# A change to a kernel

A Trainium2 kernel in Tile for eight cores. Each change is traced through the code before it is run; then its result is given, and at the end why.

## The inputs

From the reference program:

~~~python
kernel_name = 'mk_adj_resnorm_d2_adj_128_e95858'
def setup_float32(seed: int = 0):
    np.random.seed(seed)
    _w = jnp.asarray
    def _rec_inputs():
        import jax
        import jax.numpy as jnp
        _gk = jax.random.key(0)
        x = -0.000929 + 1 * jax.random.normal(jax.random.fold_in(_gk, 1), (3327, 128), jnp.float32)
        _w = (1.0 + jnp.arange(3327, dtype=jnp.float32)) ** -0.5
        _w = _w / _w.mean()
        _pij = jnp.clip(0.00480914 * _w[:, None] * _w[None, :], 0.0, 1.0)
        _a = jax.random.uniform(jax.random.fold_in(_gk, 2), (3327, 3327)) < _pij
        _a = jnp.logical_or(_a, jnp.eye(3327, dtype=bool))
        _af = _a.astype(jnp.float32)
        adj = _af
        return x, adj
    x, adj = _rec_inputs()
    def _L0_gnn_setup():
        import jax, jax.numpy as jnp
        import numpy as np
        N = 8192
        D = 128
        EDGE_P = 0.005
        key = jax.random.key(0)
        kx, ka, kb = jax.random.split(key, 3)
        x = jax.random.normal(kx, (N, D), dtype=jnp.float32)
        adj = (jax.random.uniform(ka, (N, N)) < EDGE_P).astype(jnp.float32)
        adj = jnp.maximum(adj, jnp.eye(N, dtype=jnp.float32))
        beta = jax.random.uniform(kb, (1,), dtype=jnp.float32)
        return {'x': x, 'adj': adj, 'beta': beta}
    _L0_gnn_all = _L0_gnn_setup()
    _L0_gnn_in = {k: v for k, v in _L0_gnn_all.items() if k in ('beta', )}
    del _L0_gnn_all
    def _L1_gnn_setup():
        import jax, jax.numpy as jnp
        import numpy as np
        N = 1024
        D = 128
        H = 8
        key = jax.random.key(0)
        ks = jax.random.split(key, 7)
        s = (D * H) ** (-0.5)
        return {'x': jax.random.normal(ks[0], (N, D), dtype=jnp.float32), 'spatial_encoding': jax.random.normal(ks[1], (N, N), dtype=jnp.float32), 'edge_encoding': jax.random.normal(ks[2], (N, N), dtype=jnp.float32), 'Wq': jax.random.normal(ks[3], (D * H, D), dtype=jnp.float32) * s, 'Wk': jax.random.normal(ks[4], (D * H, D), dtype=jnp.float32) * s, 'Wv': jax.random.normal(ks[5], (D * H, D), dtype=jnp.float32) * s, 'Wo': jax.random.normal(ks[6], (D, D * H), dtype=jnp.float32) * s}
    _L1_gnn_all = _L1_gnn_setup()
    _L1_gnn_in = {k: v for k, v in _L1_gnn_all.items() if k in ('Wq', 'Wk', 'Wv', 'Wo', )}
    del _L1_gnn_all
    return {
        "x": x,
        "adj": adj,
        "L0_gnn_beta": _L0_gnn_in["beta"],
        "L1_gnn_Wq": _L1_gnn_in["Wq"],
        "L1_gnn_Wk": _L1_gnn_in["Wk"],
        "L1_gnn_Wv": _L1_gnn_in["Wv"],
        "L1_gnn_Wo": _L1_gnn_in["Wo"],
    }
def setup_inputs():
    return {k: jnp.asarray(v).astype(jnp.bfloat16) for k, v in setup_float32(0).items()}
~~~

## The kernel

This version passes the check below.

~~~python
import concourse.bass as bass
import concourse.tile as tile
from concourse import mybir
from concourse.masks import make_identity
from concourse.kernels.custom_comms.mesh import tile_mesh_allgather_device
N = 3327
NP = 3328
D = 128
H = 8
NT = 26
NBK = 7
BW = 480
WC = [60] * 6 + [56]
XW = NT * 60
HG = 4
GL = 417 * 128
PAD = 144
OTL = PAD + 53376
CH = 416
GROUPS = [list(range(8))]
BF = mybir.dt.bfloat16
F32 = mybir.dt.float32
ACTF = mybir.ActivationFunctionType
ALU = mybir.AluOpType
AX = mybir.AxisListType
PSUM = bass.MemoryType.PSUM
LR = 105
RT = [(0, 104), (104, 104), (208, 104), (312, 105)]
def input_shard_spec():
    return {}
def kernel(tc, ins, outs):
    nc = tc.nc
    x, adj, beta = ins["x"], ins["adj"], ins["L0_gnn_beta"]
    wq, wk, wv, wo = ins["L1_gnn_Wq"], ins["L1_gnn_Wk"], ins["L1_gnn_Wv"], ins["L1_gnn_Wo"]
    out = outs[0]
    pid = nc.partition_id()
    r416 = pid * 416
    r56 = pid * 56
    row_first = (r416 + 3326) % 3327
    row_last = (r416 + 415) % 3327
    off = 128 - pid * 16
    qkv_d = [nc.dram_tensor(n, [H, GL], BF) for n in ("q_scr", "k_scr", "v_scr")]
    ot_d = nc.dram_tensor("o_scr", [H + 1, OTL], F32)
    e_in = [nc.dram_tensor(f"e_own{b}", [128, NT * w], BF) for b, w in enumerate(WC)]
    e_d = [nc.dram_tensor(f"e_all{b}", [8, 128, NT * w], BF) for b, w in enumerate(WC)]
    pools = []
    def mkpool(name, bufs, **kw):
        p = tc.alloc_tile_pool(name=name, bufs=bufs, **kw)
        pools.append(p)
        return p
    persist = mkpool("persist", 1)
    lw = mkpool("lw", 1)
    epool = mkpool("epool", 2)
    qk = mkpool("qk", 2)
    ps_s = mkpool("ps_s", 2, space=PSUM)
    ps_v = mkpool("ps_v", 1, space=PSUM)
    pro = tc.alloc_tile_pool(name="pro", bufs=1)
    ident = persist.tile([128, 128], BF, name="ident")
    x1 = persist.tile([128, 4, D], F32, name="x1")
    woT = persist.tile([128, H, D], BF, name="woT")
    fin = persist.tile([128, 4, D], BF, name="fin")
    mhalf = persist.tile([128, 1], F32, name="mhalf")
    eps_l0 = persist.tile([128, 1], F32, name="eps_l0")
    x_nat = persist.tile([128, NT, D], BF, name="x_nat")
    xT = persist.tile([128, NP], BF, name="xT")
    nb = persist.tile([128, NP], F32, name="nb")
    xl = persist.tile([128, 4, D], BF, name="xl")
    xlT = persist.tile([128, 4, 128], BF, name="xlT")
    nl = persist.tile([128, 4], F32, name="nl")
    beta_bc = persist.tile([128, 1], F32, name="beta_bc")
    wT = [persist.tile([128, H, 128], BF, name=f"wT{i}") for i in range(3)]
    bnext = persist.tile([128, D], F32, name="bnext")
    bsend = persist.tile([128, D], F32, name="bsend")
    def load_rows(dst, src, t, eng):
        if t == 0:
            eng.dma_start(out=dst[0:1], in_=src[bass.ds(row_first, 1), :])
            eng.dma_start(out=dst[1:105], in_=src[bass.ds(r416, 104), :])
        elif t < 3:
            eng.dma_start(out=dst[0:105], in_=src[bass.ds(r416 + (104 * t - 1), 105), :])
        else:
            eng.dma_start(out=dst[0:104], in_=src[bass.ds(r416 + 311, 104), :])
            eng.dma_start(out=dst[104:105], in_=src[bass.ds(row_last, 1), :])
    def ln_a(h, nr):
        st = lw.tile([128, 6], F32, name="ln_st")
        mv = lw.tile([128, 2], F32, name="ln_mv", bufs=2)
        rs = lw.tile([128, 1], F32, name="ln_rs", bufs=2)
        nc.vector.bn_stats(out=st[:nr], in_=h)
        nc.vector.bn_aggr(out=mv[:nr], in_=st[:nr])
        nc.gpsimd.tensor_scalar(out=rs[:nr], in0=mv[:nr, 1:2], scalar1=1e-5, scalar2=None, op0=ALU.add)
        nc.gpsimd.tensor_tensor(out=rs[:nr], in0=rs[:nr], in1=mhalf[:nr], op=ALU.pow)
        return mv, rs
    def ln_b(h, nr, o, ln):
        nc.vector.tensor_scalar(out=o, in0=h, scalar1=ln[0][:nr, 0:1], scalar2=ln[1][:nr], op0=ALU.subtract, op1=ALU.mult)
    def big(name):
        return lw.tile([128, NP], BF, name=name, tag="big", bufs=3)
    def e_rows(b, dst, eng):
        if b < 6:
            eng.dma_start(out=dst[0:60], in_=adj[bass.ds(pid * 60 + BW * b, 60), :])
        else:
            eng.dma_start(out=dst[0:55], in_=adj[bass.ds(r56 + 2880, 55), :])
            eng.dma_start(out=dst[55:56], in_=adj[bass.ds((r56 + 2935) % 3327, 1), :])
    def e_load(b0):
        a = qk.tile([128, NP], BF, name="qT" if b0 == 0 else "kT") if b0 < 4 else big("adj_e")
        nc.gpsimd.memset(a[:, N:NP], 0.0)
        e_rows(b0, a[0:60, 0:N], nc.sync)
        if b0 < 6:
            e_rows(b0 + 1, a[60:120, 0:N], nc.sync)
        return a
    def stile(shape, dt):
        return ps_s.tile(shape, dt, name="s", tag="s")
    def l0_mask(cs, adjt, nr, c0, w):
        md = lw.tile([128, CH], F32, name="madd", bufs=2)
        nc.gpsimd.tensor_scalar(out=md[:nr, 0:w], in0=adjt[:nr, c0:c0 + w], scalar1=1e9, scalar2=-1e9,
                                op0=ALU.mult, op1=ALU.add)
        nc.vector.scalar_tensor_tensor(out=cs[:nr, c0:c0 + w], in0=cs[:nr, c0:c0 + w], scalar=beta_bc[:nr],
                                       in1=md[:nr, 0:w], op0=ALU.mult, op1=ALU.add)
    def l0_softmax(st, nm=8):
        nr = st["nr"]
        mx = lw.tile([128, 1], F32, name="mx")
        nc.vector.tensor_reduce(out=mx[:nr], in_=st["mxs"][:nr, 0:nm], op=ALU.max, axis=AX.X, negate=True)
        pr = big("pr")
        nc.gpsimd.memset(pr[:, N:NP], 0.0)
        sm = lw.tile([128, 1], F32, name="sm")
        nc.scalar.activation(out=pr[:nr, 0:N], in_=st["cs"][:nr, 0:N], func=ACTF.Exp, bias=mx[:nr], scale=1.0,
                             accum_out=sm[:nr])
        st["pr"], st["sm"] = pr, sm
        st["prT"] = lw.tile([128, NT, 106], BF, name="prT")
    def l0_tr(st, t0, n, mk):
        nr, n = st["nr"], min(n, NT - t0)
        p = mk([128, n, 128], BF)
        for k in range(n):
            nc.tensor.transpose(p[:, k, :nr], st["pr"][:nr, (t0 + k) * 128:(t0 + k + 1) * 128], ident[:nr, :nr])
        nc.vector.tensor_copy(out=st["prT"][:, t0:t0 + n, :nr], in_=p[:, 0:n, :nr])
    def l0_pv(st, t, mk, k0, k1):
        nr = st["nr"]
        if k0 == 0:
            st["po"] = mk([128, 128], F32)
        for k in range(k0, k1):
            nc.tensor.matmul(st["po"][:nr], st["prT"][:, k, :nr], x_nat[:, k, :], start=(k == 0), stop=(k == NT - 1))
    def l0_x(st, t):
        nr = st["nr"]
        rv = lw.tile([128, 1], F32, name="rv")
        nc.vector.reciprocal(out=rv[:nr], in_=st["sm"][:nr])
        hh = lw.tile([128, D], F32, name="hh")
        nc.vector.scalar_tensor_tensor(out=hh[:nr], in0=st["po"][:nr], scalar=rv[:nr], in1=xl[:nr, t, :],
                                       op0=ALU.mult, op1=ALU.add)
        st["hh"] = hh
        st["ln"] = ln_a(hh[:nr], nr)
    def l0_y(st, t):
        nr = st["nr"]
        x1b = lw.tile([128, D], BF, name="x1b")
        ln_b(st["hh"][:nr], nr, x1b[:nr], st["ln"])
        ln_b(st["hh"][:nr], nr, x1[:nr, t, :], st["ln"])
        st["x1b"] = x1b
    def l0_x1t(st, mk):
        nr = st["nr"]
        p = mk([128, 128], BF)
        nc.tensor.transpose(p[:, :nr], st["x1b"][:nr], ident[:nr, :nr])
        st["x1T"] = lw.tile([128, 128], BF, name="x1T")
        nc.vector.tensor_copy(out=st["x1T"][:, :nr], in_=p[:, :nr])
    def l0_qkv(st, t, i, k, mk, use_act):
        nr, i0 = st["nr"], RT[t][0]
        q0 = 0 if t == 0 else 1
        p = mk([128, 512], F32)
        nc.tensor.matmul(p[:nr], st["x1T"][:, :nr], wT[i][:].rearrange("c h m -> c (h m)")[:, k * 512:(k + 1) * 512],
                         start=True, stop=True)
        qs = lw.tile([128, 4, 128], BF, name="qs", bufs=6)
        o = qs[:nr].rearrange("p h m -> p (h m)")
        if use_act:
            nc.scalar.copy(out=o, in_=p[:nr])
        else:
            nc.vector.tensor_copy(out=o, in_=p[:nr])
        nc.sync.dma_start(out=qkv_d[i][4 * k:4 * k + 4, (i0 + q0) * 128:(i0 + nr) * 128].rearrange("h (i m) -> i h m", m=128),
                          in_=qs[q0:nr])
    def e_make(b0):
        a = adj_e[b0]
        nbk = 2 if b0 < 6 else 1
        w = WC[b0]
        ech = pro.tile([128, 2 * XW], BF, name="ech", bufs=2)
        ev = ech[:, 0:nbk * NT * w].rearrange("p (b t c) -> p b t c", b=nbk, c=w)
        for t0 in range(0, NT, 8):
            n = min(8, NT - t0)
            tag = "av" if t0 % 16 == 0 else "misc"
            p = ps_v.tile([128, 8, 128], BF, name=tag, tag=tag)
            for k in range(n):
                nc.tensor.transpose(p[:, k, :nbk * w], a[:nbk * w, (t0 + k) * 128:(t0 + k + 1) * 128], ident[:nbk * w, :nbk * w])
            nc.scalar.activation(out=ev[:, :, t0:t0 + n, :].rearrange("p b t c -> p t b c"),
                                 in_=p[:, 0:n, 0:nbk * w].rearrange("p t (b c) -> p t b c", c=w), func=ACTF.Exp, scale=2.0)
        for q in range(nbk):
            if b0 + q > 0:
                nc.scalar.dma_start(out=e_in[b0 + q][:, :], in_=ech[:, q * NT * w:(q + 1) * NT * w])
        return ech
    def e_gather(b):
        tile_mesh_allgather_device(tc, e_d[b][:, :, :], e_in[b][:, :], replica_groups=GROUPS)
    def e_fetch(b):
        e = epool.tile([128, 8 * XW], BF, name="E")
        w = WC[b]
        ev = e[:, 0:8 * NT * w]
        nc.sync.dma_start(out=ev.rearrange("p (r f) -> p r f", r=8), in_=e_d[b][:, :, :].rearrange("r p f -> p r f"))
        return ev.rearrange("p (r t c) -> p t r c", r=8, c=w)
    def misc(shape, dt):
        return ps_v.tile(shape, dt, name="misc", tag="misc")
    def alloc_qk():
        qT = qk.tile([128, NP], BF, name="qT")
        kT = qk.tile([128, NP], BF, name="kT")
        vA = qk.tile([128, NT, 80], BF, name="vA")
        nc.gpsimd.memset(qT[:], 0.0)
        nc.gpsimd.memset(kT[:], 1.0)
        nc.gpsimd.memset(vA[:, :, 64:80], 0.0)
        return {"qT": qT, "kT": kT, "vA": vA}
    def memset_v(h):
        h["vT"] = big("vT")
        nc.gpsimd.memset(h["vT"][:, 0:N], 1.0)
        nc.gpsimd.memset(h["vT"][:, N:NP], 0.0)
    def load_qk(h, hg, engs):
        for i, tl in enumerate((h["qT"], h["kT"], h["vT"])):
            for j in range(4):
                d = hg * 4 + j
                eng = engs[3] if i == 2 and j == 3 else engs[i]
                eng.dma_start(out=tl[32 * j:32 * j + 8, 0:N], in_=qkv_d[i][:, bass.ds(off + d * N, N)])
    def build_v(h, t0, n, mk):
        n = min(n, NT - t0)
        p = mk([128, n, 128], BF)
        for k in range(n):
            nc.tensor.transpose(p[:, k, :], h["vT"][:, (t0 + k) * 128:(t0 + k + 1) * 128], ident[:])
        nc.vector.tensor_copy(out=h["vA"][:, t0:t0 + n, 0:64].rearrange("p a (j c) -> p a j c", c=16),
                              in_=p[:, 0:n, :].rearrange("p a (j c) -> p a j c", c=32)[:, :, :, 0:16])
    prologue = tc.manual_schedule()
    prologue.__enter__()
    nc.scalar.preload_act_table_set("sqrt_and_others")
    nc.vector.memset(x_nat[:, NT - 1, :], 0.0)
    nc.vector.memset(xl[:], 0.0)
    ones_bf = pro.tile([128, 128], BF, name="ones_bf")
    nc.vector.memset(ones_bf[:], 1.0)
    nc.sync.dma_start(out=x_nat[:, 0:13, :], in_=x[0:1664, :].rearrange("(t p) c -> p t c", p=128))
    nc.scalar.dma_start(out=x_nat[:, 13:25, :], in_=x[1664:3200, :].rearrange("(t p) c -> p t c", p=128))
    nc.sync.dma_start(out=x_nat[0:127, 25, :], in_=x[3200:3327, :])
    load_rows(xl[:, 0, :], x, 0, nc.scalar)
    beta_sb = pro.tile([1, 1], BF, name="beta_sb")
    nc.scalar.dma_start(out=beta_sb[:], in_=beta[:].unsqueeze(0))
    make_identity(nc, ident[:])
    adj_e = {0: e_load(0)}
    adj_l0 = big("adj_l0")
    load_rows(adj_l0[:, 0:N], adj, 0, nc.scalar)
    nc.gpsimd.memset(mhalf[:], -0.5)
    nc.gpsimd.memset(eps_l0[:], 1e-7)
    half = pro.tile([128, 1], F32, name="half")
    nc.gpsimd.memset(half[:], 0.5)
    for t in range(1, 4):
        load_rows(xl[:, t, :], x, t, nc.gpsimd)
    adj_e[2] = e_load(2)
    wn = []
    for i, wsrc in enumerate((wq, wk, wv)):
        wt = pro.tile([128, 8, D], BF, name=f"w_nat{i}")
        nc.sync.dma_start(out=wt[:], in_=wsrc[:, :].rearrange("(b p) c -> p b c", p=128))
        wn.append(wt)
    wo_nat = pro.tile([128, 1024], BF, name="wo_nat")
    nc.sync.dma_start(out=wo_nat[:], in_=wo[:, :])
    adj_e[4] = e_load(4)
    md0 = epool.tile([128, 8 * XW], BF, name="E")[:, 0:2 * NP].bitcast(F32)
    for c0 in range(0, N, 3 * CH):
        w3 = min(3 * CH, N - c0)
        nc.gpsimd.tensor_scalar(out=md0[:LR, c0:c0 + w3], in0=adj_l0[:LR, c0:c0 + w3], scalar1=1e9, scalar2=-1e9,
                                op0=ALU.mult, op1=ALU.add)
    xsq = pro.tile([128, NP], BF, name="xsq")
    for t0 in (0, 13):
        p = stile([128, 13, 128], BF)
        for k in range(13):
            nc.tensor.transpose(p[:, k, :], x_nat[:, t0 + k, :], ident[:])
        src = p[:].rearrange("p a b -> p (a b)")
        nc.vector.tensor_copy(out=xT[:, t0 * 128:(t0 + 13) * 128], in_=src)
        nc.scalar.activation(out=xsq[:, t0 * 128:(t0 + 13) * 128], in_=src, func=ACTF.Square)
    nl2 = pro.tile([128, 4], F32, name="nl2")
    sqj = pro.tile([128, 128], F32, name="sqj")
    def local_norms(t0, t1):
        for t in range(t0, t1):
            nc.scalar.activation(out=sqj[:], in_=xl[:, t, :], func=ACTF.Square, accum_out=nl2[:, t:t + 1])
    def local_pow(t0, t1):
        nc.gpsimd.tensor_tensor(out=nl[:, t0:t1], in0=nl2[:, t0:t1], in1=half[:].to_broadcast([128, t1 - t0]), op=ALU.pow)
    def local_t(t0, t1):
        p = misc([128, t1 - t0, 128], BF)
        for t in range(t0, t1):
            nc.tensor.transpose(p[:, t - t0, :], xl[:, t, :], ident[:])
        nc.vector.tensor_copy(out=xlT[:, t0:t1, :], in_=p[:])
    local_norms(0, 1)
    local_pow(0, 1)
    hd = alloc_qk()
    local_t(0, 1)
    for c0 in range(0, NP, 1536):
        w = min(1536, NP - c0)
        p = stile([128, 3, 512], F32)
        for k in range(0, w, 512):
            ww = min(512, w - k)
            nc.tensor.matmul(p[:, k // 512, 0:ww], ones_bf[:], xsq[:, c0 + k:c0 + k + ww], start=True, stop=True)
        nc.scalar.activation(out=nb[:, c0:c0 + w], in_=p[:].rearrange("p a b -> p (a b)")[:, 0:w], func=ACTF.Sqrt)
    nc.scalar.preload_act_table_set("natural_log_exp_and_others")
    pb = misc([128, 1], F32)
    nc.tensor.matmul(pb[:], ones_bf[0:1, :], beta_sb[:], start=True, stop=True)
    nc.vector.tensor_copy(out=beta_bc[:], in_=pb[:])
    nr = LR
    cs0 = lw.tile([128, NP], F32, name="cs")
    st0 = {"nr": LR, "cs": cs0, "mxs": lw.tile([128, 8], F32, name="mxs")}
    for c0 in range(0, N, 3 * CH):
        w3 = min(3 * CH, N - c0)
        nc.scalar.activation(out=cs0[:nr, c0:c0 + w3], in_=nb[:nr, c0:c0 + w3], func=ACTF.Ln, scale=nl[:nr, 0:1], bias=eps_l0[:nr])
        nc.scalar.activation(out=cs0[:nr, c0:c0 + w3], in_=cs0[:nr, c0:c0 + w3], func=ACTF.Exp, scale=-1.0)
    def scores0(ci):
        c0 = ci * 3 * CH
        w3 = min(3 * CH, N - c0)
        p = stile([128, 3, 512], F32)
        for k in range(0, w3, CH):
            ww = min(CH, w3 - k)
            nc.tensor.matmul(p[:nr, k // CH, 0:ww], xlT[:, 0, :nr], xT[:, c0 + k:c0 + k + ww], start=True, stop=True)
        for k in range(0, w3, CH):
            ww = min(CH, w3 - k)
            nc.vector.scalar_tensor_tensor(out=cs0[:nr, c0 + k:c0 + k + ww], in0=p[:nr, k // CH, 0:ww], scalar=beta_bc[:nr],
                                           in1=cs0[:nr, c0 + k:c0 + k + ww], op0=ALU.mult, op1=ALU.mult)
        eng = nc.gpsimd if ci == 1 else nc.vector
        eng.tensor_tensor(out=cs0[:nr, c0:c0 + w3], in0=cs0[:nr, c0:c0 + w3], in1=md0[:nr, c0:c0 + w3], op=ALU.add)
    def max0(ci):
        c0 = ci * 3 * CH
        w3 = min(3 * CH, N - c0)
        nc.vector.tensor_reduce(out=st0["mxs"][:nr, ci:ci + 1], in_=cs0[:nr, c0:c0 + w3], op=ALU.max, axis=AX.X)
    scores0(0)
    scores0(1)
    max0(0)
    own0 = e_make(0)
    e0 = epool.tile([128, 8 * XW], BF, name="E")
    tile_mesh_allgather_device(tc, e0[:].rearrange("p (r f) -> p r f", r=8), own0[:, 0:XW], "R p f -> S p R f",
                               replica_groups=GROUPS)
    e_cur = e0[:].rearrange("p (r t c) -> p t r c", r=8, c=60)
    scores0(2)
    max0(2)
    max0(1)
    local_norms(1, 4)
    e_make(2)
    l0_softmax(st0, 3)
    def weight_t(i, tag):
        p = ps_v.tile([128, 8, 128], BF, name=tag, tag=tag)
        for b in range(8):
            nc.tensor.transpose(p[:, b, :], wn[i][:, b, :], ident[:])
        nc.vector.tensor_copy(out=wT[i][:].rearrange("c h m -> c m h"), in_=p[:].rearrange("c b (q h) -> c (b q) h", h=H))
    weight_t(0, "misc")
    weight_t(1, "av")
    adj_e[6] = e_load(6)
    for t0 in (0, 13):
        l0_tr(st0, t0, 13, stile)
    l0_pv(st0, 0, stile, 0, NT)
    weight_t(2, "misc")
    local_t(1, 4)
    e_make(4)
    l0_x(st0, 0)
    l0_y(st0, 0)
    l0_x1t(st0, stile)
    for k in range(2):
        for i in range(3):
            l0_qkv(st0, 0, i, k, stile, i != 1)
    memset_v(hd)
    load_qk(hd, 0, (nc.sync, nc.scalar, nc.gpsimd, nc.gpsimd))
    e_make(6)
    p = misc([128, 8, 128], BF)
    for h in range(H):
        nc.tensor.transpose(p[:, h, :], wo_nat[:].rearrange("o (m h) -> o h m", h=H)[:, h, :], ident[:])
    nc.vector.tensor_copy(out=woT[:], in_=p[:])
    for t0 in (0, 13):
        build_v(hd, t0, 13, stile)
    e_gather(1)
    local_pow(1, 4)
    nc.sync.dma_start(out=e_d[0][:, :, :].rearrange("r p f -> p r f"), in_=e0[:].rearrange("p (r f) -> p r f", r=8))
    nc.gpsimd.memset(fin[:], 0.0)
    nc.gpsimd.memset(bnext[:], 0.0)
    nc.gpsimd.memset(bsend[:], 0.0)
    zpad = pro.tile([H + 1, PAD], F32, name="zpad")
    nc.gpsimd.memset(zpad[:], 1.0)
    nc.gpsimd.memset(zpad[0:H], 0.0)
    nc.gpsimd.dma_start(out=ot_d[:, 0:PAD], in_=zpad[:])
    nc.gpsimd.dma_start(out=ot_d[:, PAD + 16 * N:OTL], in_=zpad[:])
    heads = {0: hd}
    prologue.__exit__(None, None, None)
    pro.release()
    work = mkpool("work", 5, reuse_waits="tile")
    small = mkpool("small", 1, reuse_waits="tile")
    def finish_tasks(t):
        i0, nr = RT[t]
        st = {}
        def load():
            st["orow"] = small.tile([128, H + 1, 128], F32, name="orow")
            nc.sync.dma_start(out=st["orow"][:nr],
                              in_=ot_d[:, bass.ds(PAD - off + i0 * 128, nr * 128)].rearrange("h (i m) -> i h m", m=128))
        def recip():
            st["rec"] = small.tile([128, 128], F32, name="rec")
            nc.vector.reciprocal(out=st["rec"][:nr], in_=st["orow"][:nr, H, :])
        def norm(h0):
            if h0 == 0:
                st["on"] = small.tile([128, H, 128], BF, name="on")
            nc.vector.tensor_mul(out=st["on"][:nr, h0:h0 + 4], in0=st["orow"][:nr, h0:h0 + 4, :],
                                 in1=st["rec"][:nr].unsqueeze(1).to_broadcast([nr, 4, 128]))
        def trans():
            p = misc([128, 8, 128], BF)
            for h in range(H):
                nc.tensor.transpose(p[:, h, :nr], st["on"][:nr, h, :], ident[:nr, :nr])
            st["oT"] = small.tile([128, H, 128], BF, name="oT")
            nc.vector.tensor_copy(out=st["oT"][:, :, :nr], in_=p[:, :, :nr])
        def proj():
            py = misc([128, D], F32)
            for h in range(H):
                nc.tensor.matmul(py[:nr], st["oT"][:, h, :nr], woT[:, h, :], start=(h == 0), stop=(h == H - 1))
            hh = st["hh"] = small.tile([128, D], F32, name="hh2")
            if t == 0:
                nc.vector.tensor_copy(out=bsend[0:1, :], in_=py[0:1])
            nc.vector.tensor_add(out=hh[:nr], in0=py[:nr], in1=x1[:nr, t, :])
            if t == 3:
                nc.vector.tensor_add(out=hh[:nr], in0=hh[:nr], in1=bnext[:nr])
            st["ln"] = ln_a(hh[:nr], nr)
        def done():
            ln_b(st["hh"][:nr], nr, fin[:nr, t, :], st["ln"])
        def swap():
            bevery = big("bevery")[:].bitcast(F32)[:, 0:8 * D].rearrange("p (r c) -> p r c", r=8)
            tile_mesh_allgather_device(tc, bevery, bsend[:], "R p f -> S p R f", replica_groups=GROUPS)
            nc.gpsimd.dma_start(out=bnext[104:105, :], in_=bevery[0:1, bass.ds((pid + 1) % 8, 1), :])
        tasks = [load, None, None, recip, lambda: norm(0), lambda: norm(4), trans, None, proj, None, done]
        return tasks + [swap] if t == 0 else tasks
    def store_rows(ts):
        nt = len(ts)
        every = big("every")[:, 0:8 * nt * D]
        tile_mesh_allgather_device(tc, every.rearrange("p (r f) -> p r f", r=8),
                                   fin[:, ts[0]:ts[0] + nt, :].rearrange("p a b -> p (a b)"),
                                   "R p f -> S p R f", replica_groups=GROUPS)
        ev = every.rearrange("p (r t c) -> p r t c", r=8, c=D)
        o7 = out[0:2912, :].rearrange("(r i) o -> i r o", i=416)
        for k, t in enumerate(ts):
            i0, nr = RT[t]
            p0 = 1 if t == 0 else 0
            g0 = i0 + p0 - 1
            eng = nc.sync
            eng.dma_start(out=o7[g0:g0 + nr - p0], in_=ev[p0:nr, 0:7, k, :])
            nr7 = nr if t < 3 else 104
            (eng if nt > 1 else nc.scalar).dma_start(out=out[2912 + g0:2912 + g0 + nr7 - p0, :], in_=ev[p0:nr7, 7, k, :])
    scale = float(D) ** -0.5
    def l0_tasks(t):
        st = {"nr": LR}
        nr = st["nr"]
        def begin():
            st["cs"] = lw.tile([128, NP], F32, name="cs")
            st["mxs"] = lw.tile([128, 8], F32, name="mxs")
            st["adj"] = big("adj_bg")
            load_rows(st["adj"][:, 0:N], adj, t, nc.sync)
        def chunk(c):
            c0, w = c * CH, min(CH, N - c * CH)
            def start():
                cs = st["cs"]
                nc.vector.tensor_scalar(out=cs[:nr, c0:c0 + w], in0=nb[:nr, c0:c0 + w], scalar1=nl[:nr, t:t + 1],
                                        scalar2=1e-7, op0=ALU.mult, op1=ALU.add)
            def rcp(q0):
                cs, qw = st["cs"], min(104, w - q0)
                nc.vector.reciprocal(out=cs[:nr, c0 + q0:c0 + q0 + qw], in_=cs[:nr, c0 + q0:c0 + q0 + qw])
            def mult():
                cs = st["cs"]
                p = misc([128, CH], F32)
                nc.tensor.matmul(p[:nr, 0:w], xlT[:, t, :nr], xT[:, c0:c0 + w], start=True, stop=True)
                nc.vector.tensor_mul(out=cs[:nr, c0:c0 + w], in0=p[:nr, 0:w], in1=cs[:nr, c0:c0 + w])
            def mask():
                l0_mask(st["cs"], st["adj"], nr, c0, w)
            def cmax():
                nc.vector.tensor_reduce(out=st["mxs"][:nr, c:c + 1], in_=st["cs"][:nr, c0:c0 + w], op=ALU.max, axis=AX.X)
            return [start] + [lambda q0=q0: rcp(q0) for q0 in range(0, w, 104)] + [mult, mask, cmax]
        tasks = [begin]
        for c in range(8):
            tasks += chunk(c)
        tasks += [lambda: l0_softmax(st), None]
        tasks += [lambda t0=t0: l0_tr(st, t0, 4, misc) for t0 in range(0, NT, 4)]
        tasks += [lambda k0=k0: l0_pv(st, t, misc, k0, min(k0 + 7, NT)) for k0 in range(0, NT, 7)]
        tasks += [lambda: l0_x(st, t), lambda: l0_y(st, t), lambda: l0_x1t(st, misc)]
        tasks += [lambda i=i, k=k: l0_qkv(st, t, i, k, misc, False) for k in range(2) for i in range(3)]
        return tasks
    gs = []
    for t0 in range(0, 24, 3):
        for j in range(4):
            gs.append([(t0 + q, (j + q) % 4) for q in range(3)])
    gs += [[(24, 0), (24, 1), (24, 2)], [(25, 0), (25, 1), (25, 2)], [(24, 3), (25, 3)]]
    NG = len(gs)
    flat = [p for g in gs for p in g]
    first = {j: min(i for i, p in enumerate(flat) if p[1] == j) for j in range(4)}
    final = {j: max(i for i, p in enumerate(flat) if p[1] == j) for j in range(4)}
    units = [(hg, b) for hg in range(HG) for b in range(NBK)]
    pend = []
    def emit_av(item):
        hg, b, pr, pairs, av, base = item
        vA = heads[hg]["vA"]
        for k, (t, j) in enumerate(pairs):
            nc.tensor.matmul(av[32 * j:32 * j + 32, 0:8 * WC[b]], vA[:, t, 16 * j:16 * j + 32], pr[:, k, :],
                             start=(base + k == first[j]), stop=(base + k == final[j]))
        if base + len(pairs) == len(flat):
            osb = small.tile([128, BW], F32, name="osb", bufs=2)
            nw = min(BW, N - b * BW)
            nc.vector.tensor_copy(out=osb[:, 0:nw], in_=av[:, 0:nw])
            for j in range(4):
                c0 = PAD + (hg * 4 + j) * N + b * BW
                (nc.sync if j % 2 else nc.gpsimd).dma_start(out=ot_d[:, c0:c0 + nw], in_=osb[32 * j:32 * j + 9, 0:nw])
    with tc.manual_schedule(engines={mybir.EngineType.PE}):
        bg, gap, gcount = [], 2, 0
        for ui, (hg, b) in enumerate(units):
            w = 8 * WC[b]
            if b == 0:
                fl = finish_tasks(hg - 1) if hg > 0 else []
                if hg == 3:
                    bg = [None, None] + [f for f in fl for f in (f, None)] + [None, lambda: store_rows([0, 1, 2])]
                else:
                    bg = l0_tasks(hg + 1)
                    if fl:
                        bg = bg[:4] + fl + bg[4:]
                bg = [None, None] + bg
            e_next = None
            if hg == 0 and b + 2 < NBK:
                e_gather(b + 2)
            av = ps_v.tile([128, 512], F32, name="av")
            h = heads[hg]
            base = 0
            for gi, pairs in enumerate(gs):
                n = len(pairs)
                if gi == 2 and ui + 1 < len(units):
                    e_next = e_fetch(units[ui + 1][1])
                s = stile([128, 3, 512], F32)
                for k, (t, j) in enumerate(pairs):
                    nc.tensor.matmul(s[:, k, 0:w], h["kT"][32 * j:32 * j + 9, t * 128:(t + 1) * 128],
                                     h["qT"][32 * j:32 * j + 9, b * BW:b * BW + w], start=True, stop=True)
                pe = work.tile([128, 3, BW], BF, name="pe", bufs=3)
                nc.scalar.activation(out=pe[:, 0:n, 0:w], in_=s[:, 0:n, 0:w], func=ACTF.Exp, scale=scale)
                pm = work.tile([128, 3, BW], BF, name="pm")
                ts = [t for t, _ in pairs]
                def cut(tl):
                    return tl[:, 0:n, 0:w].rearrange("p t (r c) -> p t r c", r=8)
                if ts[0] == ts[-1]:
                    ev = e_cur[:, ts[0]].unsqueeze(1).to_broadcast([128, n, 8, w // 8])
                else:
                    ev = e_cur[:, ts[0]:ts[0] + n]
                nc.vector.tensor_mul(out=cut(pm), in0=cut(pe), in1=ev)
                pend.append((hg, b, pm[:, :, 0:w], pairs, av, base))
                base += n
                gcount += 1
                if gcount % 2 == 0:
                    while len(pend) > 2:
                        emit_av(pend.pop(0))
                elif bg:
                    task = bg.pop(0)
                    if task:
                        task()
                if hg + 1 < HG and b == NBK - 1:
                    assert not bg, (hg, len(bg))
                    if gi == 0:
                        heads[hg + 1] = alloc_qk()
                        memset_v(heads[hg + 1])
                        load_qk(heads[hg + 1], hg + 1, (nc.sync, nc.gpsimd, nc.sync, nc.gpsimd))
                    elif gi >= 18 and gi % 2 == 0 and (gi - 18) // 2 * 4 < NT:
                        build_v(heads[hg + 1], (gi - 18) // 2 * 4, 4, misc)
            e_cur = e_next
        while pend:
            emit_av(pend.pop(0))
        for f in finish_tasks(3):
            if f:
                f()
    store_rows([3])
    for pool in reversed(pools):
        pool.release()
~~~

## The check

Each version is built for the chip and then run in the instruction-level simulator with its race detector on. The run must end, and the outputs must be finite and agree with the reference within bounds. A version can fail by a data race, a semaphore race, a deadlock, NaN or inf, wrong values, a read of memory that it has not written, or a refusal by the build. The simulator fills memory that was never written with NaN and refuses most reads of bytes that still belong to an earlier tile. Tile gives a tile its slot at its first write; tiles of one tag take their slots in the order in which the code first writes them, while other ready work may be reordered; a deadlock over slots is found when the kernel is built. The race detector takes semaphore waits and drains, with what follows from them, as order. Queue order serves between TensorE's matmuls and transposes, except in the row-tile case below; on another engine it does not order a compute instruction's write after an earlier compute instruction's read, whatever the distance. It also counts as data races, when nothing orders them, two engines on one PSUM bank and 32-partition quadrant, reads included; two matmuls from different row tiles of one tiling mode into one bank and quadrant; and two Pool instructions in which different Q7 cores both read or both write the same 16 partitions, the cores being counted from each operand's start partition. A wait on an engine's compute instruction covers its earlier compute instructions. Most reads of SBUF or PSUM bytes last written under another tensor's name are refused, padding included.

## Change 1, to the kernel above

~~~diff
--- before.py
+++ after.py
@@ -67,6 +67,7 @@
     xl = persist.tile([128, 4, D], BF, name="xl")
     xlT = persist.tile([128, 4, 128], BF, name="xlT")
     nl = persist.tile([128, 4], F32, name="nl")
+    nl_bg = persist.tile([128, 4], F32, name="nl_bg")
     beta_bc = persist.tile([128, 1], F32, name="beta_bc")
     wT = [persist.tile([128, H, 128], BF, name=f"wT{i}") for i in range(3)]
     bnext = persist.tile([128, D], F32, name="bnext")
@@ -80,6 +81,11 @@
         else:
             eng.dma_start(out=dst[0:104], in_=src[bass.ds(r416 + 311, 104), :])
             eng.dma_start(out=dst[104:105], in_=src[bass.ds(row_last, 1), :])
+    deferred = [False]
+    def later(f):
+        if deferred[0]:
+            return f
+        f()
     def ln_a(h, nr):
         st = lw.tile([128, 6], F32, name="ln_st")
         mv = lw.tile([128, 2], F32, name="ln_mv", bufs=2)
@@ -100,7 +106,7 @@
             eng.dma_start(out=dst[0:55], in_=adj[bass.ds(r56 + 2880, 55), :])
             eng.dma_start(out=dst[55:56], in_=adj[bass.ds((r56 + 2935) % 3327, 1), :])
     def e_load(b0):
-        a = qk.tile([128, NP], BF, name="qT" if b0 == 0 else "kT") if b0 < 4 else big("adj_e")
+        a = qk.tile([128, NP], BF, name="qT" if b0 == 0 else "kT") if b0 < 4 else big("adj_e") if b0 == 6 else pro.tile([128, NP], BF, name="xsq", tag="xsq")
         nc.gpsimd.memset(a[:, N:NP], 0.0)
         e_rows(b0, a[0:60, 0:N], nc.sync)
         if b0 < 6:
@@ -108,21 +114,28 @@
         return a
     def stile(shape, dt):
         return ps_s.tile(shape, dt, name="s", tag="s")
-    def l0_mask(cs, adjt, nr, c0, w):
+    def l0_mask_a(adjt, nr, c0, w):
         md = lw.tile([128, CH], F32, name="madd", bufs=2)
         nc.gpsimd.tensor_scalar(out=md[:nr, 0:w], in0=adjt[:nr, c0:c0 + w], scalar1=1e9, scalar2=-1e9,
                                 op0=ALU.mult, op1=ALU.add)
+        return md
+    def l0_mask_b(cs, md, nr, c0, w):
         nc.vector.scalar_tensor_tensor(out=cs[:nr, c0:c0 + w], in0=cs[:nr, c0:c0 + w], scalar=beta_bc[:nr],
                                        in1=md[:nr, 0:w], op0=ALU.mult, op1=ALU.add)
-    def l0_softmax(st, nm=8):
+    def l0_softmax(st, nm=8, parts=1):
         nr = st["nr"]
         mx = lw.tile([128, 1], F32, name="mx")
         nc.vector.tensor_reduce(out=mx[:nr], in_=st["mxs"][:nr, 0:nm], op=ALU.max, axis=AX.X, negate=True)
         pr = big("pr")
         nc.gpsimd.memset(pr[:, N:NP], 0.0)
-        sm = lw.tile([128, 1], F32, name="sm")
-        nc.scalar.activation(out=pr[:nr, 0:N], in_=st["cs"][:nr, 0:N], func=ACTF.Exp, bias=mx[:nr], scale=1.0,
-                             accum_out=sm[:nr])
+        sm = lw.tile([128, 2], F32, name="sm")
+        cuts = [0, N] if parts == 1 else [0, 13 * 128, N]
+        for k in range(parts):
+            c0, c1 = cuts[k], cuts[k + 1]
+            nc.scalar.activation(out=pr[:nr, c0:c1], in_=st["cs"][:nr, c0:c1], func=ACTF.Exp, bias=mx[:nr], scale=1.0,
+                                 accum_out=sm[:nr, k:k + 1])
+        if parts == 2:
+            nc.vector.tensor_add(out=sm[:nr, 0:1], in0=sm[:nr, 0:1], in1=sm[:nr, 1:2])
         st["pr"], st["sm"] = pr, sm
         st["prT"] = lw.tile([128, NT, 106], BF, name="prT")
     def l0_tr(st, t0, n, mk):
@@ -130,7 +143,7 @@
         p = mk([128, n, 128], BF)
         for k in range(n):
             nc.tensor.transpose(p[:, k, :nr], st["pr"][:nr, (t0 + k) * 128:(t0 + k + 1) * 128], ident[:nr, :nr])
-        nc.vector.tensor_copy(out=st["prT"][:, t0:t0 + n, :nr], in_=p[:, 0:n, :nr])
+        return later(lambda: nc.vector.tensor_copy(out=st["prT"][:, t0:t0 + n, :nr], in_=p[:, 0:n, :nr]))
     def l0_pv(st, t, mk, k0, k1):
         nr = st["nr"]
         if k0 == 0:
@@ -140,7 +153,7 @@
     def l0_x(st, t):
         nr = st["nr"]
         rv = lw.tile([128, 1], F32, name="rv")
-        nc.vector.reciprocal(out=rv[:nr], in_=st["sm"][:nr])
+        nc.vector.reciprocal(out=rv[:nr], in_=st["sm"][:nr, 0:1])
         hh = lw.tile([128, D], F32, name="hh")
         nc.vector.scalar_tensor_tensor(out=hh[:nr], in0=st["po"][:nr], scalar=rv[:nr], in1=xl[:nr, t, :],
                                        op0=ALU.mult, op1=ALU.add)
@@ -157,21 +170,23 @@
         p = mk([128, 128], BF)
         nc.tensor.transpose(p[:, :nr], st["x1b"][:nr], ident[:nr, :nr])
         st["x1T"] = lw.tile([128, 128], BF, name="x1T")
-        nc.vector.tensor_copy(out=st["x1T"][:, :nr], in_=p[:, :nr])
+        return later(lambda: nc.vector.tensor_copy(out=st["x1T"][:, :nr], in_=p[:, :nr]))
     def l0_qkv(st, t, i, k, mk, use_act):
         nr, i0 = st["nr"], RT[t][0]
         q0 = 0 if t == 0 else 1
         p = mk([128, 512], F32)
         nc.tensor.matmul(p[:nr], st["x1T"][:, :nr], wT[i][:].rearrange("c h m -> c (h m)")[:, k * 512:(k + 1) * 512],
                          start=True, stop=True)
-        qs = lw.tile([128, 4, 128], BF, name="qs", bufs=6)
-        o = qs[:nr].rearrange("p h m -> p (h m)")
-        if use_act:
-            nc.scalar.copy(out=o, in_=p[:nr])
-        else:
-            nc.vector.tensor_copy(out=o, in_=p[:nr])
-        nc.sync.dma_start(out=qkv_d[i][4 * k:4 * k + 4, (i0 + q0) * 128:(i0 + nr) * 128].rearrange("h (i m) -> i h m", m=128),
-                          in_=qs[q0:nr])
+        def out():
+            qs = lw.tile([128, 4, 128], BF, name="qs", bufs=6)
+            o = qs[:nr].rearrange("p h m -> p (h m)")
+            if use_act:
+                nc.scalar.copy(out=o, in_=p[:nr])
+            else:
+                nc.vector.tensor_copy(out=o, in_=p[:nr])
+            nc.sync.dma_start(out=qkv_d[i][4 * k:4 * k + 4, (i0 + q0) * 128:(i0 + nr) * 128].rearrange("h (i m) -> i h m", m=128),
+                              in_=qs[q0:nr])
+        return later(out)
     def e_make(b0):
         a = adj_e[b0]
         nbk = 2 if b0 < 6 else 1
@@ -223,8 +238,8 @@
         p = mk([128, n, 128], BF)
         for k in range(n):
             nc.tensor.transpose(p[:, k, :], h["vT"][:, (t0 + k) * 128:(t0 + k + 1) * 128], ident[:])
-        nc.vector.tensor_copy(out=h["vA"][:, t0:t0 + n, 0:64].rearrange("p a (j c) -> p a j c", c=16),
-                              in_=p[:, 0:n, :].rearrange("p a (j c) -> p a j c", c=32)[:, :, :, 0:16])
+        return later(lambda: nc.vector.tensor_copy(out=h["vA"][:, t0:t0 + n, 0:64].rearrange("p a (j c) -> p a j c", c=16),
+                                                   in_=p[:, 0:n, :].rearrange("p a (j c) -> p a j c", c=32)[:, :, :, 0:16]))
     prologue = tc.manual_schedule()
     prologue.__enter__()
     nc.scalar.preload_act_table_set("sqrt_and_others")
@@ -244,7 +259,7 @@
     load_rows(adj_l0[:, 0:N], adj, 0, nc.scalar)
     nc.gpsimd.memset(mhalf[:], -0.5)
     nc.gpsimd.memset(eps_l0[:], 1e-7)
-    half = pro.tile([128, 1], F32, name="half")
+    half = persist.tile([128, 1], F32, name="half")
     nc.gpsimd.memset(half[:], 0.5)
     for t in range(1, 4):
         load_rows(xl[:, t, :], x, t, nc.gpsimd)
@@ -256,13 +271,12 @@
         wn.append(wt)
     wo_nat = pro.tile([128, 1024], BF, name="wo_nat")
     nc.sync.dma_start(out=wo_nat[:], in_=wo[:, :])
-    adj_e[4] = e_load(4)
     md0 = epool.tile([128, 8 * XW], BF, name="E")[:, 0:2 * NP].bitcast(F32)
     for c0 in range(0, N, 3 * CH):
         w3 = min(3 * CH, N - c0)
         nc.gpsimd.tensor_scalar(out=md0[:LR, c0:c0 + w3], in0=adj_l0[:LR, c0:c0 + w3], scalar1=1e9, scalar2=-1e9,
                                 op0=ALU.mult, op1=ALU.add)
-    xsq = pro.tile([128, NP], BF, name="xsq")
+    xsq = pro.tile([128, NP], BF, name="xsq", tag="xsq")
     for t0 in (0, 13):
         p = stile([128, 13, 128], BF)
         for k in range(13):
@@ -270,7 +284,7 @@
         src = p[:].rearrange("p a b -> p (a b)")
         nc.vector.tensor_copy(out=xT[:, t0 * 128:(t0 + 13) * 128], in_=src)
         nc.scalar.activation(out=xsq[:, t0 * 128:(t0 + 13) * 128], in_=src, func=ACTF.Square)
-    nl2 = pro.tile([128, 4], F32, name="nl2")
+    nl2 = persist.tile([128, 4], F32, name="nl2")
     sqj = pro.tile([128, 128], F32, name="sqj")
     def local_norms(t0, t1):
         for t in range(t0, t1):
@@ -285,6 +299,14 @@
     local_norms(0, 1)
     local_pow(0, 1)
     hd = alloc_qk()
+    nc.gpsimd.memset(fin[:], 0.0)
+    nc.gpsimd.memset(bnext[:], 0.0)
+    nc.gpsimd.memset(bsend[:], 0.0)
+    zpad = pro.tile([H + 1, PAD], F32, name="zpad")
+    nc.gpsimd.memset(zpad[:], 1.0)
+    nc.gpsimd.memset(zpad[0:H], 0.0)
+    nc.gpsimd.dma_start(out=ot_d[:, 0:PAD], in_=zpad[:])
+    nc.gpsimd.dma_start(out=ot_d[:, PAD + 16 * N:OTL], in_=zpad[:])
     local_t(0, 1)
     for c0 in range(0, NP, 1536):
         w = min(1536, NP - c0)
@@ -294,6 +316,7 @@
             nc.tensor.matmul(p[:, k // 512, 0:ww], ones_bf[:], xsq[:, c0 + k:c0 + k + ww], start=True, stop=True)
         nc.scalar.activation(out=nb[:, c0:c0 + w], in_=p[:].rearrange("p a b -> p (a b)")[:, 0:w], func=ACTF.Sqrt)
     nc.scalar.preload_act_table_set("natural_log_exp_and_others")
+    adj_e[4] = e_load(4)
     pb = misc([128, 1], F32)
     nc.tensor.matmul(pb[:], ones_bf[0:1, :], beta_sb[:], start=True, stop=True)
     nc.vector.tensor_copy(out=beta_bc[:], in_=pb[:])
@@ -334,29 +357,31 @@
     max0(1)
     local_norms(1, 4)
     e_make(2)
-    l0_softmax(st0, 3)
-    def weight_t(i, tag):
+    l0_softmax(st0, 3, 2)
+    def weight_t(i, tag, copy):
         p = ps_v.tile([128, 8, 128], BF, name=tag, tag=tag)
         for b in range(8):
             nc.tensor.transpose(p[:, b, :], wn[i][:, b, :], ident[:])
-        nc.vector.tensor_copy(out=wT[i][:].rearrange("c h m -> c m h"), in_=p[:].rearrange("c b (q h) -> c (b q) h", h=H))
-    weight_t(0, "misc")
-    weight_t(1, "av")
+        copy(out=wT[i][:].rearrange("c h m -> c m h"), in_=p[:].rearrange("c b (q h) -> c (b q) h", h=H))
     adj_e[6] = e_load(6)
+    weight_t(0, "misc", nc.vector.tensor_copy)
+    weight_t(1, "av", nc.vector.tensor_copy)
     for t0 in (0, 13):
         l0_tr(st0, t0, 13, stile)
+    weight_t(2, "misc", nc.scalar.copy)
     l0_pv(st0, 0, stile, 0, NT)
-    weight_t(2, "misc")
-    local_t(1, 4)
-    e_make(4)
     l0_x(st0, 0)
     l0_y(st0, 0)
     l0_x1t(st0, stile)
+    mks = [stile, stile, misc, lambda sh, dt: ps_v.tile(sh, dt, name="av", tag="av")]
     for k in range(2):
         for i in range(3):
-            l0_qkv(st0, 0, i, k, stile, i != 1)
+            l0_qkv(st0, 0, i, k, mks[(3 * k + i) % 4], i != 1)
+    local_t(1, 4)
+    local_pow(1, 4)
     memset_v(hd)
     load_qk(hd, 0, (nc.sync, nc.scalar, nc.gpsimd, nc.gpsimd))
+    e_make(4)
     e_make(6)
     p = misc([128, 8, 128], BF)
     for h in range(H):
@@ -364,17 +389,8 @@
     nc.vector.tensor_copy(out=woT[:], in_=p[:])
     for t0 in (0, 13):
         build_v(hd, t0, 13, stile)
+    nc.vector.tensor_copy(out=nl_bg[:], in_=nl[:])
     e_gather(1)
-    local_pow(1, 4)
-    nc.sync.dma_start(out=e_d[0][:, :, :].rearrange("r p f -> p r f"), in_=e0[:].rearrange("p (r f) -> p r f", r=8))
-    nc.gpsimd.memset(fin[:], 0.0)
-    nc.gpsimd.memset(bnext[:], 0.0)
-    nc.gpsimd.memset(bsend[:], 0.0)
-    zpad = pro.tile([H + 1, PAD], F32, name="zpad")
-    nc.gpsimd.memset(zpad[:], 1.0)
-    nc.gpsimd.memset(zpad[0:H], 0.0)
-    nc.gpsimd.dma_start(out=ot_d[:, 0:PAD], in_=zpad[:])
-    nc.gpsimd.dma_start(out=ot_d[:, PAD + 16 * N:OTL], in_=zpad[:])
     heads = {0: hd}
     prologue.__exit__(None, None, None)
     pro.release()
@@ -400,25 +416,27 @@
             for h in range(H):
                 nc.tensor.transpose(p[:, h, :nr], st["on"][:nr, h, :], ident[:nr, :nr])
             st["oT"] = small.tile([128, H, 128], BF, name="oT")
-            nc.vector.tensor_copy(out=st["oT"][:, :, :nr], in_=p[:, :, :nr])
+            return later(lambda: nc.vector.tensor_copy(out=st["oT"][:, :, :nr], in_=p[:, :, :nr]))
         def proj():
             py = misc([128, D], F32)
             for h in range(H):
                 nc.tensor.matmul(py[:nr], st["oT"][:, h, :nr], woT[:, h, :], start=(h == 0), stop=(h == H - 1))
-            hh = st["hh"] = small.tile([128, D], F32, name="hh2")
-            if t == 0:
-                nc.vector.tensor_copy(out=bsend[0:1, :], in_=py[0:1])
-            nc.vector.tensor_add(out=hh[:nr], in0=py[:nr], in1=x1[:nr, t, :])
-            if t == 3:
-                nc.vector.tensor_add(out=hh[:nr], in0=hh[:nr], in1=bnext[:nr])
-            st["ln"] = ln_a(hh[:nr], nr)
+            def add():
+                hh = st["hh"] = small.tile([128, D], F32, name="hh2")
+                if t == 0:
+                    nc.vector.tensor_copy(out=bsend[0:1, :], in_=py[0:1])
+                nc.vector.tensor_add(out=hh[:nr], in0=py[:nr], in1=x1[:nr, t, :])
+                st["ln"] = ln_a(hh[:nr], nr)
+            return later(add)
         def done():
             ln_b(st["hh"][:nr], nr, fin[:nr, t, :], st["ln"])
         def swap():
             bevery = big("bevery")[:].bitcast(F32)[:, 0:8 * D].rearrange("p (r c) -> p r c", r=8)
             tile_mesh_allgather_device(tc, bevery, bsend[:], "R p f -> S p R f", replica_groups=GROUPS)
             nc.gpsimd.dma_start(out=bnext[104:105, :], in_=bevery[0:1, bass.ds((pid + 1) % 8, 1), :])
-        tasks = [load, None, None, recip, lambda: norm(0), lambda: norm(4), trans, None, proj, None, done]
+        if t == 3:
+            nc.vector.tensor_add(out=x1[:, 3, :], in0=x1[:, 3, :], in1=bnext[:])
+        tasks = [load, None, None, recip, lambda: norm(0), lambda: norm(4), trans, proj, None, done]
         return tasks + [swap] if t == 0 else tasks
     def store_rows(ts):
         nt = len(ts)
@@ -449,18 +467,20 @@
             c0, w = c * CH, min(CH, N - c * CH)
             def start():
                 cs = st["cs"]
-                nc.vector.tensor_scalar(out=cs[:nr, c0:c0 + w], in0=nb[:nr, c0:c0 + w], scalar1=nl[:nr, t:t + 1],
+                nc.vector.tensor_scalar(out=cs[:nr, c0:c0 + w], in0=nb[:nr, c0:c0 + w], scalar1=nl_bg[:nr, t:t + 1],
                                         scalar2=1e-7, op0=ALU.mult, op1=ALU.add)
             def rcp(q0):
                 cs, qw = st["cs"], min(104, w - q0)
+                if q0 == 0:
+                    st["md"] = l0_mask_a(st["adj"], nr, c0, w)
                 nc.vector.reciprocal(out=cs[:nr, c0 + q0:c0 + q0 + qw], in_=cs[:nr, c0 + q0:c0 + q0 + qw])
             def mult():
                 cs = st["cs"]
                 p = misc([128, CH], F32)
                 nc.tensor.matmul(p[:nr, 0:w], xlT[:, t, :nr], xT[:, c0:c0 + w], start=True, stop=True)
-                nc.vector.tensor_mul(out=cs[:nr, c0:c0 + w], in0=p[:nr, 0:w], in1=cs[:nr, c0:c0 + w])
+                return lambda: nc.vector.tensor_mul(out=cs[:nr, c0:c0 + w], in0=p[:nr, 0:w], in1=cs[:nr, c0:c0 + w])
             def mask():
-                l0_mask(st["cs"], st["adj"], nr, c0, w)
+                l0_mask_b(st["cs"], st["md"], nr, c0, w)
             def cmax():
                 nc.vector.tensor_reduce(out=st["mxs"][:nr, c:c + 1], in_=st["cs"][:nr, c0:c0 + w], op=ALU.max, axis=AX.X)
             return [start] + [lambda q0=q0: rcp(q0) for q0 in range(0, w, 104)] + [mult, mask, cmax]
@@ -472,7 +492,7 @@
         tasks += [lambda k0=k0: l0_pv(st, t, misc, k0, min(k0 + 7, NT)) for k0 in range(0, NT, 7)]
         tasks += [lambda: l0_x(st, t), lambda: l0_y(st, t), lambda: l0_x1t(st, misc)]
         tasks += [lambda i=i, k=k: l0_qkv(st, t, i, k, misc, False) for k in range(2) for i in range(3)]
-        return tasks
+        return tasks + [None]
     gs = []
     for t0 in range(0, 24, 3):
         for j in range(4):
@@ -497,7 +517,17 @@
             for j in range(4):
                 c0 = PAD + (hg * 4 + j) * N + b * BW
                 (nc.sync if j % 2 else nc.gpsimd).dma_start(out=ot_d[:, c0:c0 + nw], in_=osb[32 * j:32 * j + 9, 0:nw])
-    with tc.manual_schedule(engines={mybir.EngineType.PE}):
+    deferred[0] = True
+    with tc.manual_schedule(engines={mybir.EngineType.PE, mybir.EngineType.DVE}):
+        held = []
+        def run(task):
+            todo = held[:]
+            held.clear()
+            for f in todo:
+                f()
+            r = task() if task else None
+            if r:
+                held.append(r)
         bg, gap, gcount = [], 2, 0
         for ui, (hg, b) in enumerate(units):
             w = 8 * WC[b]
@@ -542,9 +572,7 @@
                     while len(pend) > 2:
                         emit_av(pend.pop(0))
                 elif bg:
-                    task = bg.pop(0)
-                    if task:
-                        task()
+                    run(bg.pop(0))
                 if hg + 1 < HG and b == NBK - 1:
                     assert not bg, (hg, len(bg))
                     if gi == 0:
@@ -552,10 +580,15 @@
                         memset_v(heads[hg + 1])
                         load_qk(heads[hg + 1], hg + 1, (nc.sync, nc.gpsimd, nc.sync, nc.gpsimd))
                     elif gi >= 18 and gi % 2 == 0 and (gi - 18) // 2 * 4 < NT:
-                        build_v(heads[hg + 1], (gi - 18) // 2 * 4, 4, misc)
+                        run(lambda: build_v(heads[hg + 1], (gi - 18) // 2 * 4, 4, misc))
+                    elif gi == 32:
+                        run(None)
+                if ui == 0 and gi == 20:
+                    nc.sync.dma_start(out=e_d[0][:, :, :].rearrange("r p f -> p r f"), in_=e0[:].rearrange("p (r f) -> p r f", r=8))
             e_cur = e_next
         while pend:
             emit_av(pend.pop(0))
+        deferred[0] = False
         for f in finish_tasks(3):
             if f:
                 f()
~~~

### Trace

1. The hunks, in order.
 - `nl_bg`: a new persist tile [128,4] F32.
 - `later` and `deferred`: return the closure when the flag is set, otherwise run it.
 - `e_load`: b0=4 takes a `pro` tile with tag `xsq` instead of a `big` slot.
 - `l0_mask` is split into `l0_mask_a` (Pool) and `l0_mask_b` (DVE).
 - `l0_softmax`: `sm` grows to two columns, with an optional two-part exp.
 - `l0_tr`, `l0_x1t`, `l0_qkv`, `build_v`, `trans`, `proj`, `mult`: their PSUM evacuations are returned as closures.
 - `l0_x` reads `sm[:nr, 0:1]`.
 - `half` and `nl2` move to persist. The `fin`, `bnext`, `bsend` and `zpad` work moves earlier.
 - `e_load(4)` moves after the norm matmuls. The weight transposes, `local_t(1, 4)`, `e_make(4)` and `local_pow` are reordered; the first `l0_qkv` calls rotate over s, misc and av.
 - The `e_d[0]` store moves to unit 0, gi 20.
 - `finish_tasks`: the `bnext` add leaves `proj` and becomes an add into `x1[:, 3, :]` when t == 3.
 - `start` reads `nl_bg`; the `mask_a` call moves to the first `rcp`.
 - DVE joins the manual schedule; `run` and `held` are added, and `tasks` gains one None.

2. Does the shared tag `xsq` (bufs=1) close a cycle? The order is xsq's writes, the ones_bf matmuls that read it, then `adj_e[4] = e_load(4)`. Its first write is `nc.gpsimd.memset(a[:, N:NP], 0.0)`, which waits for those matmuls. They need the Square activations and the x loads, all earlier in the code. Nothing they need stands behind that memset, because `local_pow(0, 1)` and the `alloc_qk` memsets precede it. Closed. The `big` tag loses one tile, and its order is now adj_l0, pr, adj_e6, vT over 3 slots; vT takes the slot of adj_l0, whose readers are the md0 instructions. Closed.

3. PSUM: `s` is two slots of three banks, `av` and `misc` one bank each, eight in all. The mks rotation gives `[128,512]` F32, 2 KiB, which is one bank on `av` or `misc` and fits an `s` slot. weight_t(2) takes misc after weight_t(0) is copied out. `nc.scalar.copy` reads bf16 PSUM and writes SBUF; the PSUM page of the Trainium skill allows ScalarE to read any dtype there. Closed.

4. `sm`: with parts=2 columns 0 and 1 are both written by accum_out before `in1=sm[:nr, 1:2]` is read. With parts=1 only column 0 is written, and `l0_x` reads only `sm[:nr, 0:1]`. The cuts are 0, 1664 and 3327; `pr[:, N:NP]` is memset. Closed.

5. `nl_bg` is written by `tensor_copy(out=nl_bg[:], in_=nl[:])` on all 128 rows. `nl` columns come from `local_pow(0, 1)` and `local_pow(1, 4)`, both earlier, and `nl2` is filled by `local_norms` on full xl, which is memset. Closed.

6. The e0 store: e0 is the second E tile. At ui=0 gi=2 the fetch takes md0's slot; at ui=1 gi=2 the next fetch takes e0's slot and so waits for the DMA issued at gi=20. e_d[0] is first fetched during unit 6 for unit 7, after the store. Closed.

7. `run`/`held`: each call flushes the held closure and then runs the next task, so one misc tile is evacuated before the next misc tile is made. `mult` then `mask`: the product lands before `l0_mask_b`. `l0_tr` then `l0_pv`: the last prT copy is emitted before the first PV matmul. `trans` then `proj`: the oT copy first; `proj` then `done`: `add` sets `st["ln"]` first. The trailing None flushes the last qkv closure. build_v runs at gi 18, 20, ..., 30, seven calls for 26 blocks, and gi 32 flushes. Closed.

8. Is bg empty by b=6? A layer-0 list has begin 1, 8 × 8 chunk tasks = 64, softmax and None 2, tr 7, pv 4, x/y/x1t 3, qkv 6, None 1, total 88, plus two leading Nones = 90. With finish_tasks(0) of 10 plus swap it is 101. Groups per unit: 32 + 3 = 35; six units give 210 groups, hence 105 odd slots. 101 fits, so the assert holds.

9. `madd` is made at `rcp(0)` and read at `mask`, with one chunk in flight and bufs=2. Closed.

10. The moved `bnext` add:
`if t == 3:`
`    nc.vector.tensor_add(out=x1[:, 3, :], in0=x1[:, 3, :], in1=bnext[:])`.
It sits in the body of `finish_tasks`, so it is emitted on the call. The calls are `finish_tasks(hg - 1)` for hg 1, 2, 3, giving t = 0, 1, 2, and then `finish_tasks(3)` at the end. It runs once. All partitions 0 to 127 of both operands are read. `bnext` is covered: `nc.gpsimd.memset(bnext[:], 0.0)` and the DMA into row 104.

11. Who writes x1[:, 3, :]? `x1 = persist.tile([128, 4, D], F32, name="x1")` has no memset. The only writer is `ln_b(st["hh"][:nr], nr, x1[:nr, t, :], st["ln"])`, with `st = {"nr": LR}` and LR = 105. So partitions 0 to 104 of column block 3 are written and partitions 105 to 127 never are, 23 partitions of 512 bytes each.

12. Could something else cover those rows? Persist is the first pool, allocated for the whole kernel, so no earlier tile lies there, and no DMA, allgather or transpose names x1 as output. The old code read it only as `x1[:nr, t, :]`, with nr 104 or 105, and added `bnext[:nr]`. The new add therefore reads 23 unwritten rows, on every core and every schedule. The results there would be NaN and are not used by `proj`, which still reads `x1[:nr, t, :]`; the output rows would be right. The read itself is what the check names as a failure.

13. The remaining place: `zpad` earlier keeps the order of its two memsets and its two DMAs, with both memsets starting at partition 0 on the same cores. `half` in persist is memset before `local_pow(0, 1)`. No fault there.

14. Weighing: steps 2 to 9 and 13 leave no race, cycle or space fault. Steps 10 to 12 leave one fault that is certain on all schedules: the full-height add over x1 reads partitions 105 to 127, which nothing has written. It comes late in the code, after the last head group. Its nature is an unwritten read. The forecast is a failure by a read of never-written memory.

Verdict before the run: it reads memory that it has not written, or goes out of bounds (chance of passing: 5 in 100).

### Result

The version read memory that it had not written, or went out of bounds.

~~~text
concourse.bass_interp.WorkerFailure: Worker process crashed during simulation: 1 (exit code 1), 2 (exit code 1), 3 (exit code 1), 4 (exit code 1), 5 (exit code 1), 6 (exit code 1), 7 (exit code 1), 8 (exit code 1)
Worker 1 raised RuntimeError: Attempt to read data for sbuf tensor x1_123 (id: 7) accessed memory that's partially uninitialized
(The other workers' errors are in this exception's `raised`, and on stderr.)
~~~

## Trying a fix

Steps 10 to 12 found this fault. The message's sbuf tensor x1_123 (id: 7), read by worker 1, is `x1`; the other seven workers only show exit code 1. The moved add needs just the `nr` = 105 rows, as in the old code, and `finish_tasks` is where `nr` is known.

~~~diff
--- before.py
+++ after.py
@@ -436,5 +436,5 @@
             nc.gpsimd.dma_start(out=bnext[104:105, :], in_=bevery[0:1, bass.ds((pid + 1) % 8, 1), :])
         if t == 3:
-            nc.vector.tensor_add(out=x1[:, 3, :], in0=x1[:, 3, :], in1=bnext[:])
+            nc.vector.tensor_add(out=x1[:nr, 3, :], in0=x1[:nr, 3, :], in1=bnext[:nr])
         tasks = [load, None, None, recip, lambda: norm(0), lambda: norm(4), trans, proj, None, done]
         return tasks + [swap] if t == 0 else tasks
~~~

Partitions 0 to 104 of block 3 are written by `ln_b` with LR = 105, and `bnext` is memset in full, with row 104 set by the DMA, so the add reads only written bytes and `proj` reads the same rows. No tile, instruction or slot is added. The remaining risk is a race or a wrong value that the early stop hid, chiefly in the deferred copies and the prologue's new order. Chance of passing: 88 in 100.

The patched version passed the check.

The pass confirms that the slice bound was the only fault this check found; the patched version was not run on a chip. The patch cures the fault: no unwritten row of `x1` is read by the add. It adds no order and gives up no overlap and no part of the change, since the add keeps its new place. No other line had to change for the pass. The other hunks passed together, so none is proven alone.

## Why change 1 failed

The deciding rule is the check's: memory must be written before a VectorE add reads it, even where nothing uses the result. Before the change, `in1=x1[:nr, t, :]` and `in1=bnext[:nr]` kept both reads inside the written rows. `bnext` is memset whole, so the bound on `in0` is what removes the fault; the bounds on the other two operands keep the shapes equal.

On a chip (not run) the extra rows would hold leftover bytes. The Trainium skill's VectorE page makes each partition lane independent, and `add` reads only `x1[:nr, t, :]`, so no output would change: only the checker objects.

The trace in hindsight. Steps 10 to 12 decided it, and they hold: the pass with `[:nr]` fits their finding. Recounted: 88 layer-0 tasks, 101 with `finish_tasks(0)`, its swap and the leading Nones, 105 odd slots, and 105 written rows out of 128. The patched version keeps the shared `xsq` tag, the PSUM rotation, the deferred evacuations and the later `e_d[0]` store unchanged, so the doubts closed in steps 2 to 9 met no objection in the simulator. No second fault showed.

To carry over. When a read is moved or its slice is widened, find which bytes of each source tile are written before it, partitions included, and keep the read inside them or write the rest first.
